# A change to a kernel

A Trainium2 kernel in raw Bass. Each change is traced through the code before it is run; then its result is given, and at the end why.

## The kernel

This version passes the check below. Parts that the changes do not touch are left out, as marked.

~~~python
from contextlib import ExitStack
import concourse.bass as bass
from concourse import mybir
F32 = mybir.dt.float32
I32 = mybir.dt.int32
ALU = mybir.AluOpType
ACT = mybir.ActivationFunctionType
AX = mybir.AxisListType
P = 128
BANK = 512
LN_EPS = 1e-5
class Steps:
    def __init__(self, sem):
        self.sem, self.n = sem, 0
class Chain:
    def __init__(self, eng, steps):
        self.eng, self.steps, self.sem = eng, steps, steps.sem
# ... lines 18 to 25 left out
        self.eng.wait_ge(self.sem, self.n)
# ... lines 27 to 33 stand in the diff
    groups = [(g, min(4, MAXT - g)) for g in range(0, MAXT, 4)]
# ... lines 35 to 40 stand in the diff
    ident, before, ones, gw, gb = cst["ident"], cst["before"], cst["ones"], cst["gw"], cst["gb"]
    with ExitStack() as ctx:
        def sb(name, shape, dt=F32):
            return ctx.enter_context(nc.sbuf_tensor(f"{name}_{rep}", shape, dt))
        sems = []
        def sem(name):
            sems.append(nc.alloc_semaphore(name=f"{name}_{rep}"))
            return sems[-1]
# ... lines 49 to 62 left out
        pmax = sb("pmax", [P, NT])
        first = sb("first", [P, NT])
        wtok = sb("wtok", [P, NT])
        tot = sb("tot", [P, NE, NT])
        cum = sb("cum", [P, 1 + NE * NT])
        zero = sb("zero", [P, NE * NT])
# ... lines 69 to 76 left out
        pos = sb("pos", [P, NT], I32)
# ... lines 78 to 85 stand in the diff
        b1s = sb("b1s", [P, NB, FC])
# ... lines 87 to 93 stand in the diff
        xn_ready = sem("xn_ready")
# ... lines 95 to 100 left out
        ranks_done = sem("ranks_done")
# ... lines 102 to 107 stand in the diff
        w1_staged = sem("w1_staged")
# ... lines 109 to 111 left out
        y_ready = sem("y_ready")
        y_stored = sem("y_stored")
        x_done = sem("x_done")
        pT, pR, pRank, pTot = banks[0:2], banks[2], banks[3], banks[4]
        pX, pH, pY = banks[0:2], banks[2:4], banks[4:6]
        NC = NT // 4
# ... lines 118 to 129 left out
        with nc.Block() as block:
            @block.sync
            def _(sp):
                sp.dma_start(W1[:], a["L0_ffn_w1"].rearrange("e d f -> d e f")).then_inc(weights_in, 16)
                sp.dma_start(W2[:], a["L0_ffn_w2"].rearrange("e (j f) d -> f e j d", f=P)).then_inc(weights_in, 16)
                sp.dma_start(b2bc[:], a["L0_ffn_b2"].partition_broadcast(P)).then_inc(weights_in, 16)
                if rep == 0:
# ... lines 137 to 170 stand in the diff
                    pe.wait_ge(xnT_ready, c + 1)
# ... lines 172 to 183 left out
                logits(NC - 1).then_inc(gate_done, 1)
                pe.wait_ge(onehot_ready, 1)
# ... lines 186 to 192 stand in the diff
                def sorted_group(c):
# ... lines 194 to 228 left out
            def _(act):
                act.wait_ge(var_ready, 1)
                act.activation(rstd[:], vare[:], ACT.Sqrt).then_inc(std_ready, 1)
                for c in range(NC):
                    act.wait_ge(xnT_psum, c + 1)
# ... lines 234 to 241 stand in the diff
                        act.wait_ge(y_psum, t - 1)
# ... lines 243 to 247 left out
            def _(ve):
# ... lines 249 to 267 left out
                ch.step(ve.tensor_reduce(den[:], ex[:], AX.X, ALU.add))
# ... lines 269 to 275 stand in the diff
                ve.tensor_tensor(onehot[:], pb[:], ebc(first[:]), ALU.is_equal).then_inc(onehot_ready, 1)
# ... lines 277 to 299 left out
                def stage(t, s):
# ... lines 301 to 303 left out
                        ve.wait_ge(h_ready, FC * t - FC * (NB - 1))
# ... lines 305 to 318 stand in the diff
# ... lines 319 to 328 left out
                for c in range(FIRST):
# ... lines 330 to 336 stand in the diff
                    if t % 4 == 3:
                        up_x.then_inc(x_done, 1)
# ... lines 339 to 347 left out
def attn_project(nc, cst, mem, banks, B, L, NH, done):
    NT, NG, TB = B * L // P, B * L // BANK, 4
    DK = P // NH
# ... lines 351 to 357 stand in the diff
        def sem(name):
            return ctx.enter_context(nc.semaphore(f"a_{name}"))
# ... lines 360 to 362 left out
        Q = sb("Q", [P, NT, P])
        KR = sb("KR", [P, NT, P])
        SQ = [sb("SQ0", [P, NT, P]), XN]
# ... lines 366 to 381 left out
# ... lines 382 to 388 stand in the diff
        with nc.Block() as block:
            @block.tensor
            def _(pe):
# ... lines 392 to 409 left out
                mm.then_inc(beta_psum, 1)
# ... lines 411 to 417 stand in the diff
                        if i >= 4:
                            pe.wait_ge(raw_taken, i - 3)
                        for t in range(TB):
                            n = g * TB + t
# ... lines 422 to 428 stand in the diff
# ... lines 429 to 443 left out
                for w, src in enumerate((Q, K, KB)):
                    pe.wait_ge(*((norm_ready, w + 1) if w < 2 else (kb_ready, 1)))
                    for g in range(NG):
# ... lines 447 to 449 left out
# ... lines 450 to 457 stand in the diff
# ... lines 458 to 473 left out
                def raw(w):
                    for g in range(NG):
                        i = w * NG + g
                        act.wait_ge(raw_psum, i + 1)
                        psum = raw_ring[i % 4][:].rearrange("p (t c) -> p t c", c=P)
                        act.activation(raw_dst[w][:, g * TB:(g + 1) * TB, :], psum, ACT.Copy).then_inc(raw_taken, 1)
# ... lines 480 to 494 left out
                for w, dst in enumerate((QT, KT, KBT)):
# ... lines 496 to 503 stand in the diff
# ... lines 504 to 562 left out
def attn_delta(nc, cst, mem, banks, B, L, NH):
    C = 32
    NT, TB, DK = B * L // P, 4, P // NH
    CT = P // C
# ... lines 567 to 580 stand in the diff
        def sem(name):
            return ctx.enter_context(nc.semaphore(f"d_{name}"))
        ATP = sb("ATP", [P, NG, BANK])
        TP = sb("TP", [P, NG, BANK])
        TMP = sb("TMP", [P, 2, BANK])
# ... lines 586 to 596 stand in the diff
# ... lines 597 to 607 left out
# ... lines 608 to 616 stand in the diff
# ... lines 617 to 628 left out
        with nc.Block() as block:
            @block.tensor
            def _(pe):
# ... lines 632 to 648 left out
                def second(i):
                    pe.wait_ge(z_ready, i + 1)
                    pe.wait_ge(tt_ready, i + 1)
# ... lines 652 to 671 stand in the diff
                    if i < NG:
                        pe.wait_ge(at_ready, i + 1)
# ... lines 674 to 680 stand in the diff
# ... lines 681 to 685 left out
                def scores(g):
                    for h in range(NH):
# ... lines 688 to 691 left out
                        for t in range(TB):
                            cols = slice((g * TB + t) * P, (g * TB + t + 1) * P)
                            mm = pe.matmul(banks[4 + n % 2][:, t * P:(t + 1) * P], KT[rows, cols], QT[rows, cols], start=True, stop=True)
# ... lines 695 to 701 stand in the diff
# ... lines 702 to 729 left out
                def add_state(b, n):
                    c, t = n % CT, n // CT
                    rows, tile = slice(c * C, (c + 1) * C), b * TH + t
# ... lines 733 to 758 stand in the diff
# ... lines 759 to 775 left out
            def _(act):
# ... lines 777 to 780 left out
                for i in range(STEPS):
# ... lines 782 to 786 left out
                    cp.then_inc(bd_ready, 1)
                    act.wait_ge(tt_psum, i + 1)
# ... lines 789 to 799 stand in the diff
# ... lines 800 to 805 left out
                    cp.then_inc(bd_ready, 1)
                    act.wait_ge(wt_psum, g + 1)
# ... lines 808 to 816 stand in the diff
# ... lines 817 to 823 left out
# ... lines 824 to 846 stand in the diff
                    ve.wait_ge(at_ready, g + 1)
# ... lines 848 to 869 left out
                def mask_scores(g):
                    if g == NG - 1:
                        ve.wait_ge(tt_psum, STEPS + NG)
                    for h in range(NH):
                        n = g * NH + h
# ... lines 875 to 880 stand in the diff
# ... lines 881 to 888 left out
                def subtract(b, n):
                    c, tile = n % CT, b * TH + n // CT
                    rows = slice(c * C, (c + 1) * C)
                    ve.wait_ge(ws_psum, n * B + b + 1)
                    ve.tensor_tensor(U[rows, tile, :], U[rows, tile, :], banks[b][rows, 0:P], ALU.subtract).then_inc(u_ready, 1)
# ... lines 894 to 918 stand in the diff
    with ExitStack() as ctx:
        def sb(name, shape, dt=F32):
# ... lines 921 to 927 stand in the diff
        DSQ = sb("DSQ", [P, 2, TB, P])
        SQM = sb("SQM", [P, TB, P])
        ST, ms = mem["ST"], mem["ms"]
        STT = sb("STT", [R, NT * P])
        G = sb("G", [P, 2, NP, BANK])
# ... lines 933 to 942 left out
        tr_psum, tr_taken = sem("tr_psum"), sem("tr_taken")
        sq_ready, sq_read = sem("sq_ready"), sem("sq_read")
# ... lines 945 to 955 left out
        tok = [FSt, FLt, DEL, V]
        def half(hp):
            return slice(hp * P // NP, (hp + 1) * P // NP)
        def tiles(c):
            return slice(c * TB, (c + 1) * TB)
        with nc.Block() as block:
            @block.sync
            def _(sp):
# ... lines 964 to 967 left out
                for b in range(B):
                    cols = slice(b * L, (b + 1) * L)
                    for hp in range(NP):
                        sp.dma_start(pairs[half(hp), 0, hp, cols], FS[half(hp), b, 0:L]).then_inc(pairs_in[b], 16)
                        sp.dma_start(pairs[half(1 - hp), 0, hp, cols], FL[half(hp), b, 0:L]).then_inc(pairs_in[b], 16)
                        sp.dma_start(pairs[half(1 - hp), 1, hp, cols], VP[half(hp), b, PAD:PAD + L]).then_inc(pairs_in[b], 16)
# ... lines 974 to 986 stand in the diff
# ... lines 987 to 989 left out
                    for t in range(TB):
                        tr = pe.transpose(banks[2][0:R, t * P:(t + 1) * P], ST[:, c * TB + t, :, :, :].rearrange("p k b h -> p (k b h)"), ident[:])
# ... lines 992 to 998 stand in the diff
                        if hp == 1 and c == 0:
# ... lines 1000 to 1015 left out
                def logits(c):
# ... lines 1017 to 1019 left out
                    for t in range(TB):
                        for hp in range(NP):
                            o = t * NH * NB + hp * 2 * NB
                            mm = pe.matmul(banks[3][:, o:o + 2 * NB], G[:, c % 2, hp, t * P:(t + 1) * P], cst["w2bd"][:], start=True, stop=True)
# ... lines 1024 to 1030 stand in the diff
                        tr = pe.transpose(banks[1][:, t * P:(t + 1) * P], MIX[:, c * TB + t, :], ident[:])
                    tr.then_inc(oT_psum, 1)
# ... lines 1033 to 1049 left out
                for c in range(2, NG):
                    turn(c)
# ... lines 1052 to 1068 stand in the diff
                    act.activation(ST[:, tiles(c), 0, :, :].rearrange("p t b h -> p t (b h)"), ms[:, tiles(c), :, :].rearrange("p t b h -> p t (b h)"),
# ... lines 1070 to 1146 left out
            def _(ve):
                ch = Chain(ve, cst["dve_steps"])
                def stats(c):
# ... lines 1150 to 1160 stand in the diff
                    m = ms[:, tiles(c), :, :].rearrange("p t b h -> p (t b h)")
                    ve.tensor_scalar(m, m, 1.0 / DK, 1e-8, ALU.mult, ALU.max).then_inc(ms_ready, 1)
# ... lines 1163 to 1231 left out
def attn_consts(nc, stack, cst, a, banks, NH):
    C, DK, NB, NP = 32, P // NH, 4, NH // 2
    HID = P
    U_ = a["L0_attn_gW1"].shape[1]
    def sb(name, shape, dt=F32):
        return stack.enter_context(nc.sbuf_tensor(f"c_{name}", shape, dt))
    def sem(name):
        return stack.enter_context(nc.semaphore(f"c_{name}"))
    wm, wr, wx = (sb(n, [P, NB, NP, P]) for n in ("wm", "wr", "wx"))
    sel = sb("sel", [P, 8, 8, NH])
# ... lines 1242 to 1253 stand in the diff
    NLOAD = [0]
    def load(sp):
        def ld(dst, src):
            sp.dma_start(dst, src).then_inc(loaded, 16)
            NLOAD[0] += 16
        for w, n in enumerate(("q", "k", "v")):
            ld(cst["wqkv"][:, w, :], a[f"L0_attn_W{n}"])
# ... lines 1261 to 1266 stand in the diff
            ld(cst["gb1"][i * U_:(i + 1) * U_, :], a["L0_attn_gb1"].rearrange("(u o) -> u o", o=1))
        ld(cst["gb2"][:], a["L0_attn_gb2"].partition_broadcast(P))
        ld(cst["rtemp"][:], a["L0_attn_temp"].partition_broadcast(P))
        ld(cst["floor"][:].rearrange("p h b -> p (h b)"), a["L0_attn_eps_floor"].rearrange("h b -> (h b)").partition_broadcast(P))
# ... lines 1271 to 1277 stand in the diff
        for h in range(NH):
# ... lines 1279 to 1282 left out
    def make_masks(gp):
        n = [0]
        def sel_(dst, src, op, base, pattern, cm, last=False):
# ... lines 1286 to 1312 left out
        for i in range(4):
            s = 4 << i
            v = cst["quarter"][:, i, :].rearrange("p (b s) -> p b s", s=s)[:, :, 0:s // 2]
# ... lines 1316 to 1351 stand in the diff
        ch = Chain(ve, cst["dve_steps"])
        ve.wait_ge(masks, 1)
        for i, dst in enumerate((cst["t2mask"], cst["istack"])):
# ... lines 1355 to 1366 left out
            ins = ve.tensor_scalar(wvs[:, k, :], banks[2][:, 0:P], cst["convw"][:, 2, k:k + 1], None, ALU.mult)
# ... lines 1368 to 1370 left out
    def products(pe):
# ... lines 1372 to 1379 left out
        pe.transpose(banks[2][:, 0:P], cst["wqkv"][:, 2, :], cst["ident"][:]).then_inc(ps, 1)
        pe.wait_ge(wv_scaled, 1)
# ... lines 1382 to 1388 stand in the diff
    NT = B * L // P
    NE, _, F = a["L0_ffn_w1"].shape
    FC = F // P
    MAXT = NT + NE - 1
    NH = a["L0_attn_Wb"].shape[1]
    with ExitStack() as ctx:
        def sb(name, shape, dt=F32):
            return ctx.enter_context(nc.sbuf_tensor(name, shape, dt))
        def sem(name):
            return ctx.enter_context(nc.semaphore(name))
        banks = [ctx.enter_context(nc.psum_tensor(f"bank{i}", [P, BANK], F32)) for i in range(8)]
        X = sb("X", [P, NT, D])
        XN = sb("XN", [P, NT, D])
        XNT = sb("XNT", [P, NT * P])
        b1T = sb("b1T", [P, NE, FC])
        cst = {
            "dve_steps": Steps(sem("dve_step")),
            "ident": sb("ident", [P, P]), "before": sb("before", [P, P]), "ones": sb("ones", [P, P]),
            "gw": sb("gw", [P, NE]), "gb": sb("gb", [P, NE]),
            "falling": sb("falling", [P, NE]), "tilestart": sb("tilestart", [P, NT]), "tileno": sb("tileno", [P, MAXT]),
# ... lines 1409 to 1431 stand in the diff
# ... lines 1432 to 1437 left out
            def _(act):
# ... lines 1439 to 1448 stand in the diff
# ... lines 1449 to 1462 left out
            def _(pe):
# ... lines 1464 to 1479 stand in the diff
# ... lines 1480 to 1506 left out
~~~

## The check

Each version is built for the chip and then run in the instruction-level simulator with its race detector on. The run must end, and the outputs must be finite and agree with the reference within bounds. A version can fail by a data race, a semaphore race, a deadlock, NaN or inf, wrong values, a read of memory that it has not written, or a refusal by the build. The simulator fills memory that was never written with NaN and refuses most reads of bytes that still belong to an earlier tile. The race detector takes semaphore waits and drains, with what follows from them, as order. Queue order serves between TensorE's matmuls and transposes, except in the row-tile case below; on another engine it does not order a compute instruction's write after an earlier compute instruction's read, whatever the distance. It also counts as data races, when nothing orders them, two engines on one PSUM bank and 32-partition quadrant, reads included; two matmuls from different row tiles of one tiling mode into one bank and quadrant; and two Pool instructions in which different Q7 cores both read or both write the same 16 partitions, the cores being counted from each operand's start partition. A wait on an engine's compute instruction covers its earlier compute instructions. Most reads of SBUF or PSUM bytes last written under another tensor's name are refused, padding included.

## Change 1, to the kernel above

~~~diff
--- before.py
+++ after.py
@@ -27,7 +27,7 @@
     def step(self, ins):
         self.link(ins)
         self.wait()
-def moe_ffn(nc, rep, cst, mem, banks, NT, NE, F, load=None, make_masks=None, products=None, finish=None, taps=None, take_taps=None):
+def moe_ffn(nc, rep, cst, mem, banks, NT, NE, F, load=None, make_masks=None, products=None, finish=None):
     D = P
     FC = F // P
     MAXT = NT + NE - 1
@@ -35,6 +35,9 @@
     X, b1T, a = mem["X"], mem["b1T"], mem["a"]
     XN, XNT = mem["XN"], mem["XNT"]
     xsort, ysort = mem["xsort"][rep], mem["ysort"]
+    last = rep == 1
+    KEY = D + 2 if last else D + 1
+    WIDE = xsort.shape[1]
     NB = 4
     FIRST = 2
     HEAD = MAXT % NB + NB
@@ -78,8 +81,9 @@
         past = sb("past", [P, MAXT, NE])
         eoff = sb("eoff", [P, MAXT])
         etile = sb("etile", [P, MAXT], I32)
-        xr = sb("xr", [P, NT, D + 1])
-        xs = sb("xs", [P, MAXT, D + 1])
+        xr = sb("xr", [P, NT, WIDE])
+        xs = sb("xs", [P, MAXT, KEY])
+        base_x = sb("base_x", [P, MAXT, D]) if last else None
         row = sb("row", [P, MAXT], I32)
         xT = sb("xT", [P, MAXT, P])
         w1s = sb("w1s", [P, NB, F])
@@ -87,7 +91,7 @@
         b2t = sb("b2t", [P, MAXT, D])
         hT = sb("hT", [P, 2, FC, P])
         Y = sb("Y", [P, MAXT, D])
-        G = sb("G", [P, NT, D])
+        G = None if last else sb("G", [P, NT, D])
         var_ready = sem("var_ready")
         std_ready = sem("std_ready")
         numbered = sem("numbered")
@@ -102,6 +106,9 @@
         pos_ready = sem("pos_ready")
         etile_ready = sem("etile_ready")
         scattered = sem("scattered")
+        raw_ready = sem("raw_ready")
+        raw_loaded = [sem(f"raw_loaded{c}") for c in range(len(groups) if last else 0)]
+        base_ready = sem("base_ready")
         x_loaded = [sem(f"x_loaded{c}") for c in range(len(groups))]
         xT_psum = sem("xT_psum")
         xT_ready = sem("xT_ready")
@@ -137,34 +144,42 @@
                     load(sp)
                 sp.wait_ge(scattered, 16 * NT)
                 for c, (g, n) in enumerate(groups):
-                    sp.dma_start(xs[:, g:g + n, :], xsort[g * P:(g + n) * P, :].rearrange("(t p) d -> p t d", p=P))\
+                    sp.dma_start(xs[:, g:g + n, :], xsort[g * P:(g + n) * P, 0:KEY].rearrange("(t p) d -> p t d", p=P))\
                       .then_inc(x_loaded[c], 16)
+                if last:
+                    for c, (g, n) in enumerate(groups):
+                        sp.dma_start(base_x[:, g:g + n, :], xsort[g * P:(g + n) * P, KEY:WIDE].rearrange("(t p) d -> p t d", p=P))\
+                          .then_inc(raw_loaded[c], 16)
                 sp.wait_ge(y_stored, 16 * MAXT)
-                for c in range(NC):
-                    sp.dma_start(G[:, c * 4:(c + 1) * 4, :], ysort[c * 4 * P:(c + 1) * 4 * P, :].rearrange("(t p) d -> p t d", p=P))\
-                      .then_inc(x_loaded[c], 16)
-                if rep == 1:
+                if not last:
                     for c in range(NC):
-                        sp.wait_ge(x_done, c + 1)
-                        sp.dma_start(mem["out"][:, c * 4:(c + 1) * 4, :], X[:, c * 4:(c + 1) * 4, :]).then_inc(mem["stored"], 16)
-                    sp.wait_ge(mem["stored"], 16 * NC)
+                        sp.dma_start(G[:, c * 4:(c + 1) * 4, :], ysort[c * 4 * P:(c + 1) * 4 * P, :].rearrange("(t p) d -> p t d", p=P))\
+                          .then_inc(x_loaded[c], 16)
             @block.gpsimd
             def _(gp):
                 gp.iota(xr[:, :, D], [[P, NT]], base=0, channel_multiplier=1, allow_small_or_imprecise_dtypes=True).then_inc(numbered, 1)
                 if rep == 0:
                     make_masks(gp)
-                    gp.wait_ge(mem["pad_zero"], 32)
+                    gp.wait_ge(mem["pad_zero"][0], 16)
                 gp.wait_ge(numbered, 1)
                 gp.wait_ge(pos_ready, 1)
+                if last:
+                    gp.wait_ge(raw_ready, 1)
                 for t in range(NT):
                     gp.indirect_dma_start(xsort, bass.IndirectOffsetOnAxis(pos[:, t:t + 1], 0),
                                           xr[:, t, :], None).then_inc(scattered, 16)
+                if rep == 0:
+                    gp.wait_ge(mem["pad_zero"][1], 32)
                 for t in range(MAXT):
                     if t % 4 == 0:
                         gp.wait_ge(xT_ready, t // 4 + 1)
                     gp.wait_ge(y_ready, t + 1)
-                    gp.indirect_dma_start(ysort, bass.IndirectOffsetOnAxis(row[:, t:t + 1], 0),
-                                          Y[:, t, :], None).then_inc(y_stored, 16)
+                    if last:
+                        gp.indirect_dma_start(mem["out"], bass.IndirectOffsetOnAxis(row[:, t:t + 1], 0), Y[:, t, :], None,
+                                              bounds_check=NT * P - 1, oob_is_err=False).then_inc(y_stored, 16)
+                    else:
+                        gp.indirect_dma_start(ysort, bass.IndirectOffsetOnAxis(row[:, t:t + 1], 0),
+                                              Y[:, t, :], None).then_inc(y_stored, 16)
             @block.tensor
             def _(pe):
                 def logits(c):
@@ -186,7 +201,6 @@
                 pe.matmul(pRank[:, 0:NT * NE], before[:], onehot[:], start=True, stop=True)
                 pe.matmul(pTot[:, 0:NT * NE], ones[:], onehot[:], start=True, stop=True).then_inc(ranks_done, 1)
                 if rep == 0:
-                    taps(pe)
                     products(pe)
                 pe.wait_ge(etile_ready, 1)
                 pe.wait_ge(weights_in, 48)
@@ -234,8 +248,8 @@
                     act.activation(XNT[:, c * BANK:(c + 1) * BANK], pT[c % 2][:], ACT.Copy).then_inc(xnT_ready, 1)
                 act.wait_ge(shifted, 1)
                 act.activation(ex[:], lg[:], ACT.Exp).then_inc(exp_done, 1)
-                if rep == 0:
-                    take_taps(act)
+                if last:
+                    act.activation(xr[:, :, KEY:WIDE], X[:], ACT.Copy).then_inc(raw_ready, 1)
                 def gelu(t, s):
                     act.wait_ge(h_psum, t + 1)
                     if not before_tile(t, 2):
@@ -269,7 +283,7 @@
                 ch.step(ve.reciprocal(rden[:], den[:]))
                 ch.step(ve.tensor_tensor(pb[:], ex[:], ebc(rden[:]), ALU.mult))
                 ch.step(ve.tensor_reduce(pmax[:], pb[:], AX.X, ALU.max))
-                ve.tensor_scalar(wtok[:], pmax[:], 0.5, None, ALU.mult)
+                ve.tensor_scalar(xr[:, :, D + 1] if last else wtok[:], pmax[:], 0.5, None, ALU.mult)
                 ch.step(ve.tensor_tensor(pb[:], pb[:], ebc(pmax[:]), ALU.is_ge))
                 ch.step(ve.tensor_tensor(pb[:], pb[:], cst["falling"][:].unsqueeze(1).to_broadcast([P, NT, NE]), ALU.mult))
                 ch.step(ve.tensor_reduce(first[:], pb[:], AX.X, ALU.max))
@@ -305,14 +319,27 @@
                     ve.tensor_copy(b1s[:, s, :], b1T[:, bass.ds(e, 1), :])
                     ve.tensor_copy(b2t[:, bass.ds(t, 1), :], b2bc[:, bass.ds(e, 1), :])
                     ve.tensor_copy(w1s[:, s, :], W1[:, bass.ds(e, 1), :]).then_inc(w1_staged, 1)
+                def base_rows(t):
+                    if isinstance(t, int):
+                        for c in range(t // 4 if t < HEAD else 0, t // 4 + 1 if t < HEAD - 1 else len(groups)):
+                            ve.wait_ge(raw_loaded[c], 16)
+                    ve.scalar_tensor_tensor(base_x[:, bass.ds(t, 1), :], b2t[:, bass.ds(t, 1), :], xs[:, bass.ds(t, 1), D + 1:D + 2],
+                                            base_x[:, bass.ds(t, 1), :], ALU.mult, ALU.add).then_inc(base_ready, 1)
                 def take_y(t, s):
                     ve.wait_ge(y_psum, t + 1)
+                    if last:
+                        ve.wait_ge(base_ready, t + 1)
+                        ve.scalar_tensor_tensor(Y[:, bass.ds(t, 1), :], pY[s % 2][:, 0:D], xs[:, bass.ds(t, 1), D + 1:D + 2],
+                                                base_x[:, bass.ds(t, 1), :], ALU.mult, ALU.add).then_inc(y_ready, 1)
+                        return
                     ve.tensor_tensor(Y[:, bass.ds(t, 1), :], pY[s % 2][:, 0:D], b2t[:, bass.ds(t, 1), :], ALU.add).then_inc(y_ready, 1)
                 def around(t, s):
                     if isinstance(t, int) and FIRST + t < len(groups):
                         take_group(FIRST + t)
                     if exists(t + NB - 1):
                         stage(t + NB - 1, (s + NB - 1) % NB)
+                    if last:
+                        base_rows(t)
                     if not before_tile(t, 1):
                         take_y(t - 1, (s + NB - 1) % NB)
                 ve.wait_ge(etile_ready, 1)
@@ -330,7 +357,7 @@
                     take_group(c)
                 each_tile(ve, around)
                 take_y(MAXT - 1, (MAXT - 1) % NB)
-                for t in range(NT):
+                for t in range(0 if last else NT):
                     if t % 4 == 0:
                         ve.wait_ge(x_loaded[t // 4], 32)
                     up_x = ve.scalar_tensor_tensor(X[:, t, :], G[:, t, :], wtok[:, t:t + 1], X[:, t, :], ALU.mult, ALU.add)
@@ -351,7 +378,7 @@
     X, XN, XNT = mem["X"], mem["XN"], mem["XNT"]
     QT, KT, KBT, K, KB, V, VB, VP = (mem[n] for n in ("QT", "KT", "KBT", "K", "KB", "V", "VB", "VP"))
     ident = cst["ident"]
-    TAPS, PAD, SHIFT = cst["convw"].shape[2], VP.shape[2] - L, 32
+    TAPS, PAD = cst["convw"].shape[2], VP.shape[2] - L
     with ExitStack() as ctx:
         def sb(name, shape, dt=F32):
             return ctx.enter_context(nc.sbuf_tensor(f"a_{name}", shape, dt))
@@ -382,7 +409,7 @@
         vb_ready = sem("vb_ready")
         rb_ready, kb_ready = sem("rb_ready"), sem("kb_ready")
         nT_psum, nT_taken = sem("nT_psum"), sem("nT_taken")
-        raw_dst = [Q, KR, V, mem["DEL"]]
+        raw_dst = [Q, KR, V]
         raw_src = [QT[:], KT[:], None]
         ring = banks[2:6]
         raw_ring = [banks[i] for i in (0, 1, 6, 7)]
@@ -411,7 +438,7 @@
                 def raw(w):
                     for g in range(NG):
                         i = w * NG + g
-                        if w >= 2:
+                        if w == 2:
                             pe.wait_ge(v_ready, g + 1)
                         else:
                             pe.wait_ge((q_ready, k_ready)[w], g * BANK // L + 1)
@@ -422,7 +449,7 @@
                             if w < 2:
                                 src = raw_src[w][:, n * P:(n + 1) * P]
                             else:
-                                b, o = n * P // L, n * P % L - (SHIFT if w == 3 else 0)
+                                b, o = n * P // L, n * P % L
                                 src = VP[:, b, PAD + o:PAD + o + P]
                             tr = pe.transpose(raw_ring[i % 4][:, t * P:(t + 1) * P], src, ident[:])
                         tr.then_inc(raw_psum, 1)
@@ -450,8 +477,6 @@
                         for t in range(TB):
                             tr = pe.transpose(ring[i % 4][:, t * P:(t + 1) * P], src[:, g * TB + t, :], ident[:])
                         tr.then_inc(nT_psum, 1)
-                    if w == 0:
-                        raw(3)
             @block.scalar
             def _(act):
                 act.wait_ge(var_ready, 1)
@@ -496,8 +521,6 @@
                     for g in range(NG):
                         act.wait_ge(nT_psum, w * NG + g + 1)
                         act.activation(dst[:, g * BANK:(g + 1) * BANK], ring[(w * NG + g) % 4][:], ACT.Copy).then_inc(nT_taken, 1)
-                    if w == 0:
-                        raw(3)
             @block.gpsimd
             def _(gp):
                 nc.clear_and_free_semaphores(done)
@@ -567,14 +590,13 @@
     TH = NT // B
     NG = NT // TB
     QT, KT, KBT, K, KB, V, VB, VP = (mem[n] for n in ("QT", "KT", "KBT", "K", "KB", "V", "VB", "VP"))
-    FS, FL, FLt, DEL = (mem[n] for n in ("FS", "FL", "FLt", "DEL"))
-    FIRT = cst["firT"]
+    FS, FL, DEL = (mem[n] for n in ("FS", "FL", "DEL"))
     PAD = VP.shape[2] - L
     NL = 4
     STEPS = NL * NG
+    KL = cst["firl"].shape[1]
     STEPS_S = L // C
-    CH = P // STEPS
-    CB = P // 4
+    POOL_TAPS = 20
     with ExitStack() as ctx:
         def sb(name, shape, dt=F32):
             return ctx.enter_context(nc.sbuf_tensor(f"d_{name}", shape, dt))
@@ -586,11 +608,12 @@
         TT = sb("TT", [P, 2, BANK])
         BD = sb("BD", [P, 4, TB * NH, P])
         OI = TMP
-        WT = KBT
+        WT = sb("WT", [P, NT * P])
         UT = TMP
         VSQ = BD[:, 0, :, :]
-        U = mem["XN"]
+        U = sb("U", [P, NT, P])
         SB = sb("SB", [P, B, P])
+        FLP = mem["XN"][:].rearrange("p (b t) c -> p b (t c)", b=B)
         TAP = sb("TAP", [P, L])
         bd_zero, sb_zero = sem("bd_zero"), sem("sb_zero")
         at_psum, at_ready = sem("at_psum"), sem("at_ready")
@@ -608,9 +631,7 @@
         s_psum, s_ready = sem("s_psum"), sem("s_ready")
         oi_psum, oi_taken = sem("oi_psum"), sem("oi_taken")
         o_psum = sem("o_psum")
-        short_fir = sem("short_fir")
-        fir_psum, fir_taken = sem("fir_psum"), sem("fir_taken")
-        fl_psum, fl_taken = sem("fl_psum"), sem("fl_taken")
+        fir_step, pool_fir = sem("fir_step"), sem("pool_fir")
         vsq_ready = sem("vsq_ready")
         def spread_dst(slot, a):
             return BD[a * C:(a + 1) * C, slot, :, a * C:(a + 1) * C]
@@ -652,20 +673,6 @@
                     if i >= 2:
                         pe.wait_ge(t_ready, NG + i - 1)
                     product(pe, banks[4 + i % 2], lambda t, a: TT[:, i % 2, t * P + a * C:t * P + (a + 1) * C], 2 + i % 2).then_inc(tz_psum, 1)
-                def long_fir(i):
-                    j = i * CH // CB
-                    if i * CH % CB == 0:
-                        if j < 2:
-                            pe.wait_ge(at_ready, NG - 1 + j)
-                        else:
-                            pe.wait_ge(fir_taken, j - 1)
-                    for c in range(i * CH, (i + 1) * CH):
-                        for g in range(CT):
-                            rows, src = slice(g // 2 * 2 * C, (g // 2 + 1) * 2 * C), (DEL if g % 2 == 0 else V)
-                            mm = pe.matmul(banks[6 + j % 2][g * C:(g + 1) * C, c % CB * NT:(c % CB + 1) * NT], FIRT[rows, c, :],
-                                           src[rows, :, c], start=True, stop=True)
-                    if (i + 1) * CH % CB == 0:
-                        mm.then_inc(fir_psum, 1)
                 for i in range(STEPS):
                     transposes(i)
                     pe.wait_ge(bd_ready, i + 1)
@@ -674,7 +681,6 @@
                     if i >= 2:
                         pe.wait_ge(z_ready, i - 1)
                     product(pe, banks[i % 2], lambda t, a: ATP[:, i % NG, t * P + a * C:t * P + (a + 1) * C], i % 2).then_inc(z_psum, 1)
-                    long_fir(i)
                     if i > 0:
                         second(i - 1)
                 second(STEPS - 1)
@@ -695,7 +701,6 @@
                         mm.then_inc(m_psum, 1)
                 transposes(STEPS)
                 pe.wait_ge(t_ready, NG + STEPS)
-                pe.wait_ge(fir_taken, P // CB)
                 for g in range(NG):
                     i = STEPS + g
                     scores(g)
@@ -733,26 +738,14 @@
                     pe.wait_ge(u_ready, n * B + b + 1)
                     pe.matmul(banks[2 + b][:, 0:P], K[rows, tile, :], U[rows, tile, :], start=(n == 0),
                               stop=(n == STEPS_S - 1), skip_group_check=True).then_inc(s_psum, 1)
-                def turn_fl(n):
-                    g, t = n // TB, n % TB
-                    if t == 0 and g >= 2:
-                        pe.wait_ge(fl_taken, g - 1)
-                    tr = pe.transpose(banks[5 + g % 2 * 2][:, t * P:(t + 1) * P], FLt[:, n, :], cst["ident"][:])
-                    if t == TB - 1:
-                        tr.then_inc(fl_psum, 1)
                 for n in range(STEPS_S):
                     w_state(0, n)
                     if n > 0:
                         add_state(1, n - 1)
-                    if n == STEPS_S // 2:
-                        pe.wait_ge(fl_taken, NG)
                     q_state(0, n)
                     add_state(0, n)
                     w_state(1, n)
                     q_state(1, n)
-                    if 2 * n < NT:
-                        turn_fl(2 * n)
-                        turn_fl(2 * n + 1)
                 add_state(1, STEPS_S - 1)
                 pe.wait_ge(u_ready, B * STEPS_S)
                 pe.wait_ge(s_ready, B * STEPS_S)
@@ -789,11 +782,6 @@
                     if i >= 2:
                         act.wait_ge(tz_psum, i - 1)
                     act.activation(TT[:, i % 2, :], banks[2 + i % 2][:], ACT.Copy).then_inc(tt_ready, 1)
-                    if (i + 1) * CH % CB == 0:
-                        j = i * CH // CB
-                        act.wait_ge(fir_psum, j + 1)
-                        act.activation(FLt[:, :, j * CB:(j + 1) * CB], banks[6 + j % 2][:].rearrange("p (c n) -> p n c", n=NT),
-                                       ACT.Copy).then_inc(fir_taken, 1)
                 for g in range(NG):
                     i = STEPS + g
                     act.wait_ge(tt_psum, i + 1)
@@ -808,9 +796,6 @@
                     act.activation(WT[:, g * BANK:(g + 1) * BANK], banks[7][:], ACT.Copy).then_inc(wt_ready, 1)
                 act.wait_ge(ut_psum, NG)
                 act.activation(VSQ, V[:], ACT.Square).then_inc(vsq_ready, 1)
-                for g in range(NG):
-                    act.wait_ge(fl_psum, g + 1)
-                    act.activation(FL[:, g * BANK // L, g * BANK % L:g * BANK % L + BANK], banks[5 + g % 2 * 2][:], ACT.Copy).then_inc(fl_taken, 1)
                 for g in range(NG + 1):
                     if g < NG:
                         act.wait_ge(oi_psum, g + 1)
@@ -824,23 +809,39 @@
             def _(gp):
                 gp.memset(BD[:, 0:2, :, :].rearrange("p s m c -> p (s m c)"), 0.0).then_inc(bd_zero, 1)
                 gp.memset(SB[:], 0.0).then_inc(sb_zero, 1)
-                f = cst["firs"]
+                f = cst["firl"]
                 n = 0
-                for k in range(f.shape[1]):
+                for k in range(POOL_TAPS):
                     for b in range(B):
-                        lag = f.shape[1] - 1 - k
+                        lag = KL - 1 - k
                         src, coef = VP[:, b, PAD - lag:PAD - lag + L], f[:, k:k + 1].to_broadcast([P, L])
                         if n > 0:
-                            gp.wait_ge(short_fir, n)
-                        gp.tensor_tensor(FS[:, b, :] if k == 0 else TAP[:], src, coef, ALU.mult).then_inc(short_fir, 1)
+                            gp.wait_ge(pool_fir, n)
+                        gp.tensor_tensor(FLP[:, b, :] if k == 0 else TAP[:], src, coef, ALU.mult).then_inc(pool_fir, 1)
                         n += 1
                         if k > 0:
-                            gp.wait_ge(short_fir, n)
-                            gp.tensor_tensor(FS[:, b, :], FS[:, b, :], TAP[:], ALU.add).then_inc(short_fir, 1)
+                            gp.wait_ge(pool_fir, n)
+                            gp.tensor_tensor(FLP[:, b, :], FLP[:, b, :], TAP[:], ALU.add).then_inc(pool_fir, 1)
                             n += 1
             @block.vector
             def _(ve):
                 ch = Chain(ve, cst["dve_steps"])
+                H = L // 4
+                pieces = [(b, slice(o, o + H)) for b in range(B) for o in range(0, L, H)]
+                taps = [(FS, cst["firs"], 0, k) for k in range(cst["firs"].shape[1])] + \
+                       [(FL, cst["firl"], POOL_TAPS, k) for k in range(POOL_TAPS, KL)]
+                steps = [(tap, piece) for tap in taps for piece in pieces]
+                done = [0]
+                def fir(count):
+                    for (dst, f, first, k), (b, part) in steps[done[0]:done[0] + count]:
+                        start = PAD - (f.shape[1] - 1 - k) + part.start
+                        src = VP[:, b, start:start + H]
+                        if k == first:
+                            ve.tensor_scalar(dst[:, b, part], src, f[:, k:k + 1], None, ALU.mult).then_inc(fir_step, 1)
+                        else:
+                            ve.wait_ge(fir_step, done[0] - len(pieces) + 1)
+                            ve.scalar_tensor_tensor(dst[:, b, part], src, f[:, k:k + 1], dst[:, b, part], ALU.mult, ALU.add).then_inc(fir_step, 1)
+                        done[0] += 1
                 def stacked(ap):
                     return ap.unsqueeze(1).to_broadcast([P, TB * CT, C])
                 for g in range(NG):
@@ -875,6 +876,7 @@
                         ve.wait_ge(m_psum, n + 1)
                         ve.tensor_tensor(M[g].rearrange("p (t h) c -> p t h c", h=NH)[:, :, h, :], banks[4 + n % 2][:].rearrange("p (t c) -> p t c", c=P),
                                          cst["mmask"][:].unsqueeze(1).to_broadcast([P, TB, P]), ALU.mult).then_inc(m_ready, 1)
+                        fir(2)
                 ve.wait_ge(tz_psum, STEPS)
                 for g in range(NG):
                     mask_scores(g)
@@ -894,25 +896,26 @@
                 def state(b, n):
                     ve.wait_ge(s_psum, n * B + b + 1)
                     ve.tensor_tensor(SB[:, b, :], banks[2 + b][:, 0:P], cst["blk"][:], ALU.mult).then_inc(s_ready, 1)
-                def v_stats(c):
-                    part = slice(c * TB, (c + 1) * TB)
-                    ve.tensor_reduce(mem["ST"][:, part, 1, 3, :], V[:, part, :].rearrange("p t (h d) -> p t h d", h=NH), AX.X, ALU.max)
-                    ve.tensor_reduce(mem["ms"][:, part, 3, :], VSQ[:, part, :].rearrange("p t (h d) -> p t h d", h=NH), AX.X, ALU.add)
                 for n in range(STEPS_S):
                     subtract(0, n)
                     if n > 0:
                         state(1, n - 1)
+                    fir(1)
                     state(0, n)
                     subtract(1, n)
-                    if n % 8 == 7:
-                        if n == 7:
-                            ve.wait_ge(vsq_ready, 1)
-                        v_stats(n // 8)
+                    fir(1)
                 state(1, STEPS_S - 1)
+                fir(len(steps) - done[0])
+                ve.wait_ge(vsq_ready, 1)
+                ve.tensor_reduce(mem["ST"][:, :, 1, 3, :], V[:].rearrange("p t (h d) -> p t h d", h=NH), AX.X, ALU.max)
+                ve.tensor_reduce(mem["ms"][:, :, 3, :], VSQ.rearrange("p t (h d) -> p t h d", h=NH), AX.X, ALU.add)
+                ve.wait_ge(fir_step, len(steps))
+                ve.wait_ge(pool_fir, B * (2 * POOL_TAPS - 1))
+                ve.tensor_tensor(FL[:], FL[:], FLP, ALU.add)
 def attn_mix(nc, cst, mem, banks, B, L, NH):
     NT, NG, TB, DK = B * L // P, B * L // BANK, 4, P // NH
     NB, NP = 4, NH // 2
-    X, XNT, V, VP, FS, FL, FLt, DEL = (mem[n] for n in ("X", "XNT", "V", "VP", "FS", "FL", "FLt", "DEL"))
+    X, XNT, V, VP, FS, FL, DEL = (mem[n] for n in ("X", "XNT", "V", "VP", "FS", "FL", "DEL"))
     PAD = VP.shape[2] - L
     R = 2 * NB * NH
     ident = cst["ident"]
@@ -921,7 +924,7 @@
             return ctx.enter_context(nc.sbuf_tensor(f"m_{name}", shape, dt))
         def sem(name):
             return ctx.enter_context(nc.semaphore(f"m_{name}"))
-        FSt = sb("FSt", [P, NT, P])
+        FSt, FLt = sb("FSt", [P, NT, P]), sb("FLt", [P, NT, P])
         pairs = sb("pairs", [P, 2, NP, NT * P])
         wpair = sb("wpair", [P, 2, NP, P])
         SQ = sb("SQ", [P, 2, 2, TB, P])
@@ -974,13 +977,13 @@
             @block.tensor
             def _(pe):
                 def branches(c):
-                    for k in range(2):
-                        i = c * 2 + k
+                    for br in range(3):
+                        i = c * 3 + br
                         if i >= 2:
                             pe.wait_ge(tr_taken, i - 1)
                         for t in range(TB):
                             n = c * TB + t
-                            src = DEL[:, n, :] if k == 1 else FS[:, n * P // L, n * P % L:n * P % L + P]
+                            src = DEL[:, n, :] if br == 2 else (FS, FL)[br][:, n * P // L, n * P % L:n * P % L + P]
                             tr = pe.transpose(banks[i % 2][:, t * P:(t + 1) * P], src, ident[:])
                         tr.then_inc(tr_psum, 1)
                 def stats(c):
@@ -992,7 +995,7 @@
                     tr.then_inc(st_psum, 1)
                 def gate(c):
                     cols = slice(c * BANK, (c + 1) * BANK)
-                    pe.wait_ge(tr_taken, 2 * c + 2)
+                    pe.wait_ge(tr_taken, 3 * c + 3)
                     b = c * BANK // L
                     pe.wait_ge(pairs_in[b], 16 * 3 * NP + (16 * 2 * NP if b == 0 else 0))
                     for hp in range(NP):
@@ -1024,7 +1027,7 @@
                     mm.then_inc(logit_psum, 1)
                 def turn(c):
                     pe.wait_ge(o_ready, c + 1)
-                    pe.wait_ge(tr_taken, 2 * NG)
+                    pe.wait_ge(tr_taken, 3 * NG)
                     if c > 0:
                         pe.wait_ge(oT_taken, c)
                     for t in range(TB):
@@ -1052,17 +1055,20 @@
                     project(c)
             @block.scalar
             def _(act):
+                dst = [FSt[:].rearrange("p t c -> p (t c)"), FLt[:].rearrange("p t c -> p (t c)")]
                 def branches(c):
-                    if c >= 2:
-                        act.wait_ge(sq_read, (c - 2) * 2 + 2)
-                    act.activation(SQ[:, c % 2, 1, :, :], FLt[:, tiles(c), :], ACT.Square).then_inc(sq_ready, 1)
-                    act.wait_ge(tr_psum, c * 2 + 1)
-                    act.activation(FSt[:, tiles(c), :].rearrange("p t c -> p (t c)"), banks[0][:], ACT.Copy).then_inc(tr_taken, 1)
-                    act.wait_ge(tr_taken, c * 2 + 1)
-                    act.activation(SQ[:, c % 2, 0, :, :], FSt[:, tiles(c), :], ACT.Square).then_inc(sq_ready, 1)
-                    act.wait_ge(tr_psum, c * 2 + 2)
+                    for br in range(2):
+                        i = c * 3 + br
+                        act.wait_ge(tr_psum, i + 1)
+                        act.activation(dst[br][:, c * BANK:(c + 1) * BANK], banks[i % 2][:], ACT.Copy).then_inc(tr_taken, 1)
+                        act.wait_ge(tr_taken, i + 1)
+                        if c >= 2:
+                            act.wait_ge(sq_read, (c - 2) * 2 + br + 1)
+                        act.activation(SQ[:, c % 2, br, :, :], tok[br][:, tiles(c), :], ACT.Square).then_inc(sq_ready, 1)
+                    i = c * 3 + 2
+                    act.wait_ge(tr_psum, i + 1)
                     for hp in range(NP):
-                        cp = act.activation(pairs[half(hp), 1, hp, c * BANK:(c + 1) * BANK], banks[1][half(hp), :], ACT.Copy)
+                        cp = act.activation(pairs[half(hp), 1, hp, c * BANK:(c + 1) * BANK], banks[i % 2][half(hp), :], ACT.Copy)
                     cp.then_inc(tr_taken, 1)
                 def roots(c):
                     act.wait_ge(ms_ready, c + 1)
@@ -1150,11 +1156,10 @@
                     ve.tensor_reduce(ST[:, tiles(c), 1, 2, :], DEL[:, tiles(c), :].rearrange("p t (h d) -> p t h d", h=NH), AX.X, ALU.max)
                     ve.wait_ge(dsq_ready, c + 1)
                     ve.tensor_reduce(ms[:, tiles(c), 2, :], DSQ[:, c % 2, :, :].rearrange("p t (h d) -> p t h d", h=NH), AX.X, ALU.add).then_inc(dsq_read, 1)
-                    for k, br in enumerate((1, 0)):
-                        if br == 0:
-                            ve.wait_ge(tr_taken, c * 2 + 1)
+                    for br in range(2):
+                        ve.wait_ge(tr_taken, c * 3 + br + 1)
                         ve.tensor_reduce(ST[:, tiles(c), 1, br, :], tok[br][:, tiles(c), :].rearrange("p t (h d) -> p t h d", h=NH), AX.X, ALU.max)
-                        ve.wait_ge(sq_ready, c * 2 + k + 1)
+                        ve.wait_ge(sq_ready, c * 2 + br + 1)
                         ve.tensor_reduce(ms[:, tiles(c), br, :], SQ[:, c % 2, br, :, :].rearrange("p t (h d) -> p t h d", h=NH), AX.X, ALU.add).then_inc(sq_read, 1)
                     ve.wait_ge(dsq_read, c + 1)
                     ve.wait_ge(sq_read, (c + 1) * 2)
@@ -1242,12 +1247,6 @@
     onrep = sb("onrep", [P, 1])
     full = sb("full", [P, 2, P])
     wvs = sb("wvs", [P, 4, P])
-    SPAN = cst["firT"].shape[2]
-    firp = sb("firp", [P, SPAN])
-    firt = sb("firt", [SPAN, P])
-    slide = sb("slide", [SPAN, 5 * SPAN])
-    fir_in, firp_psum, firp_taken = sem("fir_in"), sem("firp_psum"), sem("firp_taken")
-    tap_psum, tap_taken = sem("tap_psum"), sem("tap_taken")
     wv_scaled = sem("wv_scaled")
     zeroed, loaded, step, masks, ps = sem("zeroed"), sem("loaded"), sem("step"), sem("masks"), sem("ps")
     wbr = cst["wbr"]
@@ -1261,6 +1260,7 @@
             ld(cst["convw"][:, w, :], a[f"L0_attn_{n}c_w"])
         ld(cst["wb"][:], a["L0_attn_Wb"])
         ld(cst["firs"][:], a["L0_attn_fir_s"].rearrange("h d k -> (h d) k"))
+        ld(cst["firl"][:], a["L0_attn_fir_l"].rearrange("h d k -> (h d) k"))
         gw1 = a["L0_attn_gW1"]
         for i in range(2):
             ld(cst["w1x"][:, i * U_:(i + 1) * U_], gw1[0:HID, :])
@@ -1271,7 +1271,7 @@
         ld(cst["wo"][:], a["L0_attn_Wo"])
         for h in range(NH):
             ld(onrep[h * DK:(h + 1) * DK, :], a["L0_attn_onorm_w"].rearrange("(d o) -> d o", o=1))
-        sp.wait_ge(zeroed, 6)
+        sp.wait_ge(zeroed, 5)
         for i in range(2):
             ld(cst["w2bd"][i * U_:(i + 1) * U_, i * NB:(i + 1) * NB], a["L0_attn_gW2"])
         stat = gw1[HID:HID + 3 * NB * DK, :].rearrange("(b k d) u -> k d b u", b=NB, k=3)
@@ -1316,36 +1316,8 @@
             sel_(v, v, ALU.is_ge, -s // 2, [[-s, P // s], [0, s // 2]], 1)
             sel_(v, v, ALU.is_ge, s - 1, [[s, P // s], [0, s // 2]], -1)
         gp.wait_ge(step, n[0])
-        gp.memset(slide[:], 0.0).then_inc(step, 1)
-        gp.wait_ge(step, n[0] + 1)
-        for k in (1, 3):
-            gp.tensor_copy(slide[:, k * SPAN + 1:(k + 1) * SPAN + 1], cst["ident"][0:SPAN, 0:SPAN])
         gp.tensor_copy(full[:, 1, :], cst["ident"][:]).then_inc(masks, 1)
-    def load_taps(act):
-        act.wait_ge(zeroed, 1)
-        act.dma_start(firp[:, 0:a["L0_attn_fir_l"].shape[2]], a["L0_attn_fir_l"].rearrange("h d k -> (h d) k")).then_inc(fir_in, 16)
-    def taps(pe):
-        pe.wait_ge(masks, 1)
-        pe.wait_ge(fir_in, 16)
-        pe.transpose(banks[0][0:SPAN, 0:P], firp[:], cst["ident"][:]).then_inc(firp_psum, 1)
-        pe.wait_ge(firp_taken, 1)
-        for q in range(SPAN // 4):
-            if q >= 2:
-                pe.wait_ge(tap_taken, q - 1)
-            for k in range(4):
-                t = 4 * q + k
-                mm = pe.matmul(banks[q % 2][:, k * P:(k + 1) * P], slide[:, SPAN - 1 - t:5 * SPAN - 1 - t], firt[:], start=True, stop=True)
-            mm.then_inc(tap_psum, 1)
-        pe.wait_ge(tap_taken, SPAN // 4)
-    def take_taps(act):
-        act.wait_ge(firp_psum, 1)
-        act.activation(firt[:], banks[0][0:SPAN, 0:P], ACT.Copy).then_inc(firp_taken, 1)
-        for q in range(SPAN // 4):
-            act.wait_ge(tap_psum, q + 1)
-            act.activation(cst["firT"][:, :, 4 * q:4 * q + 4].rearrange("p c t -> p t c"), banks[q % 2][:].rearrange("p (t c) -> p t c", c=P),
-                           ACT.Copy).then_inc(tap_taken, 1)
     def zero(ve):
-        ve.memset(firp[:], 0.0).then_inc(zeroed, 1)
         for z in (wm, wr, wx, wbr, cst["w2bd"]):
             ve.memset(z[:], 0.0).then_inc(zeroed, 1)
     def finish(ve):
@@ -1382,7 +1354,7 @@
         for k in range(4):
             tr = pe.transpose(banks[2][:, k * P:(k + 1) * P], wvs[:, k, :], cst["ident"][:])
         tr.then_inc(ps, 1)
-    return load, zero, make_masks, products, finish, load_taps, taps, take_taps
+    return load, zero, make_masks, products, finish
 def program(nc, a):
     x, out = a["L0_attn_x"], a["out"]
     B, L, D = x.shape
@@ -1409,23 +1381,23 @@
             "blk": sb("blk", [P, P]), "mmask": sb("mmask", [P, P]),
             "quarter": sb("quarter", [P, 4, P]), "t2mask": sb("t2mask", [P, 32]), "istack": sb("istack", [P, 32]),
             "wqkv": sb("wqkv", [P, 3, P]), "wvk": sb("wvk", [P, 4, P]), "convw": sb("convw", [P, 3, 4]), "wb": sb("wb", [P, NH]),
-            "firs": sb("firs", [P, a["L0_attn_fir_s"].shape[2]]), "firT": sb("firT", [P, P, 32]),
+            "firs": sb("firs", [P, a["L0_attn_fir_s"].shape[2]]), "firl": sb("firl", [P, a["L0_attn_fir_l"].shape[2]]),
             "w1x": sb("w1x", [P, P]), "gb1": sb("gb1", [P, 1]), "gb2": sb("gb2", [P, 4]), "rtemp": sb("rtemp", [P, NH]),
             "floor": sb("floor", [P, NH, 4]), "wo": sb("wo", [P, P]), "w2bd": sb("w2bd", [P, 8]),
             "wbr": sb("wbr", [P, 4, 2, P]), "wst": sb("wst", [32, 2, P]),
         }
-        xsort = [nc.dram_tensor(f"xsort{i}", (MAXT * P, D + 1), F32, kind="Internal").ap() for i in range(2)]
+        xsort = [nc.dram_tensor(f"xsort{i}", (MAXT * P, w), F32, kind="Internal").ap() for i, w in enumerate((D + 1, 2 * D + 2))]
         ysort = nc.dram_tensor("ysort", ((NT + MAXT) * P, D), F32, kind="Internal").ap()
         ST, ms = sb("ST", [P, NT, 2, 4, NH]), sb("ms", [P, NT, 4, NH])
         mem = {"ST": ST, "ms": ms, "stats": sb("stats", [P, NT, 6]), "mv": sb("mv", [P, NT, 2]), "X": X, "XN": XN, "XNT": XNT, "b1T": b1T, "a": a, "xsort": xsort, "ysort": ysort}
-        x_in, small_in, pad_zero, pool_step, consts, b1_psum, stored = (sem(n) for n in (
-            "x_in", "small_in", "pad_zero", "pool_step", "consts", "b1_psum", "stored"))
+        x_in, small_in, pool_step, consts, b1_psum = (sem(n) for n in ("x_in", "small_in", "pool_step", "consts", "b1_psum"))
+        pad_zero = [sem(f"pad_zero{i}") for i in range(2)]
         start = ctx.enter_context(ExitStack())
-        pad = start.enter_context(nc.sbuf_tensor("pad", [P, MAXT, D + 1], F32))
+        pad = start.enter_context(nc.sbuf_tensor("pad", [P, MAXT, D + 2], F32))
         b1rows = start.enter_context(nc.sbuf_tensor("b1rows", [NE * FC, P], F32))
-        load, zero, make_masks, products, finish, load_taps, taps, take_taps = attn_consts(nc, start, cst, a, banks, NH)
+        load, zero, make_masks, products, finish = attn_consts(nc, start, cst, a, banks, NH)
         mem["pad_zero"] = pad_zero
-        mem["stored"], mem["out"] = stored, out.rearrange("b (n p) d -> p (b n) d", p=P)
+        mem["out"] = out.rearrange("b l d -> (b l) d")
         with nc.Block() as block:
             @block.vector
             def _(ve):
@@ -1439,10 +1411,10 @@
                 act.dma_start(b1rows[:], a["L0_ffn_b1"].rearrange("e (j f) -> (e j) f", f=P)).then_inc(small_in, 16)
                 act.dma_start(cst["gw"][:], a["L0_ffn_gate_w"]).then_inc(small_in, 16)
                 act.dma_start(cst["gb"][:], a["L0_ffn_gate_b"].partition_broadcast(P)).then_inc(small_in, 16)
-                load_taps(act)
                 act.wait_ge(consts, 3)
                 for i in range(2):
-                    act.dma_start(xsort[i].rearrange("(t p) d -> p t d", p=P), pad[:]).then_inc(pad_zero, 16)
+                    act.dma_start(xsort[i][:, 0:D + 1 + i].rearrange("(t p) d -> p t d", p=P), pad[:, :, 0:D + 1 + i]).then_inc(pad_zero[i], 16)
+                act.dma_start(xsort[1][:, D + 2:2 * D + 2].rearrange("(t p) d -> p t d", p=P), pad[:, :, 0:D]).then_inc(pad_zero[1], 16)
                 act.wait_ge(b1_psum, 1)
                 act.activation(b1T[:].rearrange("p e j -> p (e j)"), banks[7][:, 0:NE * FC], ACT.Copy)
             @block.gpsimd
@@ -1464,16 +1436,16 @@
                 pe.wait_ge(small_in, 48)
                 pe.wait_ge(consts, 3)
                 pe.transpose(banks[7][:, 0:NE * FC], b1rows[:], cst["ident"][0:NE * FC, 0:NE * FC]).then_inc(b1_psum, 1)
-        done = moe_ffn(nc, 0, cst, mem, banks, NT, NE, F, load, make_masks, products, finish, taps, take_taps)
+        done = moe_ffn(nc, 0, cst, mem, banks, NT, NE, F, load, make_masks, products, finish)
         start.close()
         with ExitStack() as attn:
-            PAD = 32
+            PAD = a["L0_attn_fir_l"].shape[2] - 1
             def ab(name, shape):
                 mem[name] = attn.enter_context(nc.sbuf_tensor(name, shape, F32))
             ab("VP", [P, B, PAD + L])
-            ab("FS", [P, B, L])
-            mem["FL"] = cst["firT"][:].rearrange("p c t -> p (c t)")[:, 0:B * L].rearrange("p (b l) -> p b l", b=B)
-            for name in ("V", "DEL", "FLt"):
+            for name in ("FS", "FL"):
+                ab(name, [P, B, L])
+            for name in ("V", "DEL"):
                 ab(name, [P, NT, P])
             with ExitStack() as delta:
                 def db(name, shape):
~~~

### Trace

1. The hunks, in order.
 - `moe_ffn`: drops `taps`/`take_taps`; adds `last`, `KEY`, `WIDE`, `base_x`, `raw_ready`, `raw_loaded`, `base_ready`. `xr` widens, `xs` takes `KEY` columns, `G` goes in the last pass.
 - sync/gpsimd: split loads of `xsort`; the last pass scatters `Y` into `out`; `pad_zero` becomes two semaphores.
 - ACT/DVE: copy of X into `xr`, `wtok` into `xr[:, :, D + 1]`, `base_rows`, new `take_y`, no `up_x` loop.
 - `attn_project`: raw(3) removed.
 - `attn_delta`: PE long FIR, its banks and `FLt` turns removed; Pool runs 20 taps into XN, DVE the other taps; `WT` and `U` get own tensors; v statistics move to the end.
 - `attn_mix`: three branches per chunk on banks 0/1; `FLt` local.
 - `attn_consts`/`program`: fir tables removed, `firl` loaded, `zeroed` 5, PAD = KL-1, `xsort` widths 129 and 258, pad width 130.

2. Sizes. The old `n // 8` over `L // 32` steps and NG chunks fits B=2, L=1024, NT=16, NG=4. NE is not printed; NE=8 (MAXT 23, six groups, HEAD 7) serves as an example.

3. Row layout in the last pass. Columns 0..127 are xn, 128 the token, 129 the weight, 130..257 raw X. `KEY = D + 2` = 130 and WIDE = 258, so `xr[:, :, KEY:WIDE]` is [P,16,128], the shape of `X[:]`. Does the scatter see all columns? Pool waits `numbered`, `pos_ready` and `raw_ready`; the weight write precedes the `pos_ready` chain on DVE. No printed line of the last pass writes X.

4. Pads. `xsort[1]` gets columns 0..129 and 130..257, both on `pad_zero[1]` (32). Pool waits 16 on `pad_zero[0]` before the first scatter and 32 on `pad_zero[1]` before rep 0 ends, hence before `start.close()` and the rep 1 scatter. Is pad column 129 written? The pad initialisation is in lines left out; nothing can be concluded from it.

5. Output. Token number is t*128+p and `out` is flattened "(b l) d", which matches. Padding rows previously went into ysort rows beyond the tokens; `bounds_check=NT * P - 1, oob_is_err=False` drops such indices. Sync waits `y_stored` 16*MAXT before the block ends, so removal of `stored` loses nothing. Value: b2*w + x, then pY*w added, equal to the old X + w*(y+b2).

6. `raw_loaded` waits. t=0 waits group 0; t=4 group 1; t=6 = HEAD-1 waits groups 1..5, so register-valued tiles need no wait. `base_ready` reaches t+1 after `base_rows(t)`, and `take_y(t)` runs in `around(t + 1)` or at the end, with that wait. No cycle: `base_rows` waits only for loads that need no later tile.

7. Does `base_rows(t)` have its `b2t[t]` ordered? `stage(t)` writes it on DVE, three tiles earlier in the middle of the loop. Formerly `take_y` waited `y_psum`, which follows PE's use of the staged weights. The new read sits before that wait. `stage(t + 3)` waits `h_ready` FC*t, which proves only tile t-1's hidden layer. So at t=8 the read of `b2t[8]` rests, in the printed lines, on DVE issue order with many instructions between, among them w1s copies and several `base_rows`/`take_y`. At t=0 nearby stage copies and `take_group` calls intervene.

8. That read is a read after write. The Trainium skill's Vector engine page says the DRAIN after every DVE op does not make an immediate same-engine read-after-write safe, but that one intervening DVE op removes the stale read. At least the w1s copy stands between here. The check names write after read as unordered whatever the distance; this is the other direction. This is the least guarded access, and it does not prove a race. The other operands, xs and base_x, come from DMAs, with the group wait and `raw_loaded`; pY is the only PSUM input of `take_y`.

9. Removed taps. The block held `pe.wait_ge(masks, 1)`. `products` transposes wqkv with ident; ident was already awaited through `consts`, while the start of `products` is left out. Banks 0/1 lose taps and keep the pT/pX uses. `zeroed` now has five memsets, matched by `sp.wait_ge(zeroed, 5)`; `firl` goes through `ld`, which raises NLOAD.

10. raw(3). Both PE and ACT drop their call, so `raw_psum` and `raw_taken` end at 12 on both sides. V still waits `v_ready`.

11. Pool FIR. `pool_fir` waits n before every instruction, so TAP and FLP are fully chained; increments are B + 19*2B = 78 = `B * (2 * POOL_TAPS - 1)`. FLP is a view of XN, and U no longer uses XN. Tap k=0 starts at VP column PAD-(KL-1) = 0, in bounds.

12. DVE FIR. H=256 and eight pieces. Step i waits `i - 7`, so step i-8, the same piece of the previous tap, is complete. The first FL tap overwrites. `fir(len(steps) - done[0])` drains the rest; `fir_step` and `pool_fir` are then awaited before `FL += FLP`. All operands start at partition 0 in SBUF.

13. Removed FIR waits on PE. Banks 6/7 had been protected through `at_ready`; PE still waits `at_ready` 1..4 in the first four steps. `fir_taken` and `fl_taken` guarded only the removed bank uses and the removed reads of `FLt` among the printed lines. VSQ is BD slot 0, [P,16,128], and its reduction waits `vsq_ready`.

14. `attn_mix`. i=0,1,2,3 use banks 0,1,0,1; i≥2 waits `tr_taken` i-1, so the earlier user has left. Chunk 1 ends at i=5, count 6 = `3 * c + 3` in gate. Chunk 3 ends at 12 = `3 * NG` in turn. SQ slot reuse at c=2, br=0 waits `sq_read` 1, the count of chunk 0's first read. DVE waits `tr_taken` 3c+br+1 and `sq_ready` 2c+br+1, as ACT increments them.

15. Space. firT's 16 KiB and the global FLt's 8 KiB leave. In delta, FL, U and WT add 8 KiB each: about even. The last FFN adds roughly 20 KiB and loses 24 KiB with G and firT. No growth that threatens a limit.

16. Forecast: the counts, banks and new names close. The riskiest new access is `base_rows` reading `b2t`; the intervening `w1s` copy in `stage` closes it as far as the skill's statement reaches. If it fails, a data race there comes first; otherwise the check should pass.

Verdict before the run: it passes the check (chance of passing: 62 in 100).

### Result

The version passed the check. It also gave the right result on a Trainium2 chip.

## Why change 1 passed

A near version failed with a semaphore race:

~~~text
SemaphoreRace: DVE (I-7273) waits for semaphore $213 raw_loaded_1 >= 16, which can be met by SP (I-5917) (incremented it to 16) and also by SP (I-5922) (incremented it to 96): on hardware the wait may pass after either.
~~~

From that version to this one:

~~~diff
--- before.py
+++ after.py
@@ -108,5 +108,5 @@
         scattered = sem("scattered")
         raw_ready = sem("raw_ready")
-        raw_loaded = sem("raw_loaded")
+        raw_loaded = [sem(f"raw_loaded{c}") for c in range(len(groups) if last else 0)]
         base_ready = sem("base_ready")
         x_loaded = [sem(f"x_loaded{c}") for c in range(len(groups))]
@@ -148,7 +148,7 @@
                       .then_inc(x_loaded[c], 16)
                 if last:
-                    for g, n in groups:
+                    for c, (g, n) in enumerate(groups):
                         sp.dma_start(base_x[:, g:g + n, :], xsort[g * P:(g + n) * P, KEY:WIDE].rearrange("(t p) d -> p t d", p=P))\
-                          .then_inc(raw_loaded, 16)
+                          .then_inc(raw_loaded[c], 16)
                 sp.wait_ge(y_stored, 16 * MAXT)
                 if not last:
@@ -322,5 +322,6 @@
                 def base_rows(t):
                     if isinstance(t, int):
-                        ve.wait_ge(raw_loaded, 16 * min(t // 4 + 1, len(groups)) if t < HEAD else 16 * len(groups))
+                        for c in range(t // 4 if t < HEAD else 0, t // 4 + 1 if t < HEAD - 1 else len(groups)):
+                            ve.wait_ge(raw_loaded[c], 16)
                     ve.scalar_tensor_tensor(base_x[:, bass.ds(t, 1), :], b2t[:, bass.ds(t, 1), :], xs[:, bass.ds(t, 1), D + 1:D + 2],
                                             base_x[:, bass.ds(t, 1), :], ALU.mult, ALU.add).then_inc(base_ready, 1)
~~~

In the last pass SP issues one `base_x` load per group with no wait between them. The message shows six: I-5917 raises `raw_loaded_1` to 16 and I-5922 to 96. `base_rows` may read only groups that have landed.

In the near version all six shared one semaphore, and DVE I-7273 waited for 16. The message says either increment can meet that wait. The DMA page of the Trainium skill gives the rule: completion is not ordered across DMAs, and increments of two DMAs in flight can fill one count together, so each in-flight slot needs its own semaphore. A shared 16 therefore does not prove that group 0 landed.

Here `raw_loaded[c]` is allocated per group, group c's load increments only it, and DVE runs `ve.wait_ge(raw_loaded[c], 16)`. One DMA is the sole source of that 16. The range covers all groups: t=0 takes group 0, t=4 takes group 1, and `t // 4 + 1 if t < HEAD - 1 else len(groups)` takes every remaining one at HEAD-1, before register-valued tiles skip the waits. `pad_zero[1]` does carry two DMAs, but its only printed wait is for the full 32.

The trace in hindsight. The pass was reached without naming its main risk. Step 6 counts the `raw_loaded` waits correctly and never says why each load needs its own semaphore.

Step 7 is false: at t=8 the read "rests, in the printed lines, on DVE issue order". In `around(7)`, `take_y(6)` runs `ve.wait_ge(base_ready, t + 1)`, so 7. That covers `base_rows(6)` and the earlier `stage(9)` and `stage(8)`. Step 16 repeats it: "the intervening `w1s` copy in `stage` closes it". From t=2 the `base_ready` wait does; for t=0 and t=1 the first stages are left out.

Step 4's pad initialisation and step 9's start of `products` rested on left-out lines; the pass settles both for the checker.

To carry over. When several DMAs issued back to back feed a consumer that starts on the first of them, check that every increment a partial wait does not count is ordered after that wait or after the increments it counts, as a semaphore that only one of these DMAs increments ensures, and that the last wait before unguarded tiles covers every load.
